# A change to a kernel

A Trainium2 kernel in raw Bass. Each change is traced through the code before it is run; then its result is given, and at the end why.

## The inputs

From the reference program:

~~~python
kernel_name = 'mk_early_fusion_d1_tok_img256_r4_0afba8'
~~~

The reference program's inputs, by name, type and shape:

~~~text
x: float32 [16, 1, 224, 224]
txt: float32 [16, 32, 64]
L0_tok_pe_w: float32 [64, 1, 4, 4]
L0_tok_pe_b: float32 [64]
L0_tok_pe_ng: float32 [64]
L0_tok_pe_nb: float32 [64]
L0_tok_n1g: float32 [2, 64]
L0_tok_n1b: float32 [2, 64]
L0_tok_qkv_w: float32 [2, 192, 64]
L0_tok_qkv_b: float32 [2, 192]
L0_tok_rpb: float32 [2, 169, 8]
L0_tok_proj_w: float32 [2, 64, 64]
L0_tok_proj_b: float32 [2, 64]
L0_tok_n2g: float32 [2, 64]
L0_tok_n2b: float32 [2, 64]
L0_tok_w1: float32 [2, 256, 64]
L0_tok_b1: float32 [2, 256]
L0_tok_w2: float32 [2, 64, 256]
L0_tok_b2: float32 [2, 64]
L0_attn_ln_g: float32 [64]
L0_attn_ln_b: float32 [64]
L0_attn_fwd_w_ih: float32 [192, 64]
L0_attn_fwd_w_hh: float32 [192, 64]
L0_attn_fwd_b_ih: float32 [192]
L0_attn_fwd_b_hh: float32 [192]
L0_attn_rev_w_ih: float32 [192, 64]
L0_attn_rev_w_hh: float32 [192, 64]
L0_attn_rev_b_ih: float32 [192]
L0_attn_rev_b_hh: float32 [192]
L0_attn_gate_w: float32 [64, 128]
L0_attn_gate_b: float32 [64]
L0_attn_out_w: float32 [64, 64]
L0_attn_out_b: float32 [64]
L0_ffn_router_w: float32 [8, 64]
L0_ffn_w1: float32 [8, 64, 64]
L0_ffn_b1: float32 [8, 64]
L0_ffn_w2: float32 [8, 64, 64]
L0_ffn_b2: float32 [8, 64]
~~~

## The kernel

This version passes the check below. Parts that the changes do not touch are left out, as marked.

~~~python
import concourse.bass as bass
from concourse import mybir
from contextlib import ExitStack
F32 = mybir.dt.float32
F16 = mybir.dt.float16
I32 = mybir.dt.int32
ACT = mybir.ActivationFunctionType
ALU = mybir.AluOpType
AX = mybir.AxisListType
NIMG, HB, C = 16, 8, 64
WS, GRID = 7, 56
SHIFT = WS // 2
NTOK = GRID * GRID
NTXT = 32
S = NTOK + NTXT
NW = GRID // WS
SC = WS * GRID
WT = WS * WS
NH, HD = 8, 8
KP = 64
EPS = 1e-5
LN_EXP = "natural_log_exp_and_others"
N1G, N1B, N2G, N2B, QB, KB, VB, PB, B2, B1 = range(10)
LV = 13
PEB, PEG, PENB = 2 * LV, 2 * LV + 1, 2 * LV + 2
NVEC = 2 * LV + 3
WQ, WK, WV, WP, W1, W2 = 0, 1, 2, 3, 4, 8
LW = 12
def swin(nc, patches, wts, pew, vec, rpb, amask, hmask, consts, tok1, tok2):
    with ExitStack() as ctx:
        def sb(name, shape, dt=F32):
            return ctx.enter_context(nc.sbuf_tensor(name, shape, dt))
        def banks(name, n):
            return ctx.enter_context(nc.psum_tensor(name, [128, n, 512] if n > 1 else [128, 512], F32))
        def sem(name):
            return ctx.enter_context(nc.semaphore(name))
# ... lines 37 to 50 left out
        hm, hm4 = sb("hm", [128, NH]), sb("hm4", [128, 4])
# ... lines 52 to 56 left out
        VS = 4 * 48
# ... lines 58 to 61 left out
        R = 4
        HW = 2 * NH
# ... lines 64 to 70 left out
        P, FR, BK = banks("P", 2), banks("FR", 2), banks("BK", 2)
        T, O = banks("T", 1), banks("O", 1)
        F = [FR[:, u] for u in (0, 1)]
        B = [BK[:, u] for u in (0, 1)]
# ... lines 75 to 99 left out
        up_done, gelu_done, down_done = sem("up_done"), sem("gelu_done"), sem("down_done")
        block = ctx.enter_context(nc.Block())
        STEPS = 4
        EXP_LAG, AV_LAG = 1, 3
        NSTR = 64
        NR = 4
        NT = NSTR // NR
        def exists(t, r):
            return not isinstance(t, int) or 0 <= t * NR + r < NSTR
# ... lines 109 to 123 left out
        def natural(t):
            return t.rearrange("p (r w c) -> p w r c", r=WS, c=WS)
        def windows(t):
            return t.rearrange("p (w r c) -> p w r c", r=WS, c=WS)
        def rows(t, c0, c1):
            return t.rearrange("p (r g) -> p r g", g=GRID)[:, :, c0:c1]
# ... lines 130 to 136 left out
            def ends(layer, s, image):
                base = image * NTOK
                if layer == 0:
                    return ((base + s * SC, 0, SC),)
                head = (WS - SHIFT) * GRID
                a = base + s * SC + SHIFT * GRID
                wraps = isinstance(s, int) and s == NW - 1
                return (a, 0, head), (base if wraps else a + head, head, SC)
            def load(layer, s, image):
                src, dst, on = ((patches, px[image % 4], px_loaded[image % 4]) if layer == 0 else
                                (tok1, x[image % 4], x_loaded[image % 4]))
                for at, c0, c1 in ends(layer, s, image):
                    sp.dma_start(dst[:, c0:c1], src[:, bass.ds(at, c1 - c0)]).then_inc(on, 16)
            def store(layer, s, image):
                for at, c0, c1 in ends(layer, s, image):
                    sp.dma_start((tok2 if layer else tok1)[:, bass.ds(at, c1 - c0)],
                                 xo[image % 2][:, c0:c1]).then_inc(stored[layer][image % 2], 16)
# ... lines 154 to 182 left out
        def _(pe):
# ... lines 184 to 199 left out
            W = {}
            def transposes(n, k, wi):
                m = n + k - AV_LAG
                pe.wait_ge(probs, m + 1)
                if not isinstance(m, int) or 2 * m + wi > 0:
                    pe.wait_ge(pt_kept, 2 * m + wi)
                for j in range(4):
                    at = (j // 2) * NH + wi * 4 + 2 * (j % 2)
                    last = nc.tensor.transpose(T[:, j * 128:(j + 1) * 128],
                                               pn[(k - AV_LAG) % R][:, at:at + 2, :].rearrange("p h k -> p (h k)"), ident[:])
                last.then_inc(transposed, 1)
            def early(layer, t, r, k):
# ... lines 212 to 221 left out
                if k == 1 and exists(t, r - 2):
                    pe.wait_ge(normed["2"], g - 1)
                    for a in (0, 1):
                        mm(B[a][:, 0:SC], w_up[half[a], layer, 0, :], b_xn[half[a], :], start=True, stop=True).then_inc(up_done, 1)
                if k == 2:
                    if exists(t, r - 2):
                        pe.wait_ge(gelu_done, (g - 2) * 4 + 2)
                        for a in (0, 1):
                            mm(B[a][:, 0:SC], w_up[half[a], layer, 1, :], b_xn[half[a], :], start=True, stop=True).then_inc(up_done, 1)
                    if exists(t, r + 1):
                        pe.wait_ge(squared["1"], g + 2)
# ... lines 233 to 265 left out
            def values(g):
                for i in range(NW):
                    for e in (0, 1):
                        for a in (0, 1):
                            wv = W[WV][half[a], half[a]].rearrange("p (j e d) -> p j e d", j=4, e=2)
                            last = mm(F[a][64 * e:64 * e + KP, 32 * i:32 * i + 32], f_xn[half[a], i * WT:i * WT + KP], wv[:, :, e, :],
                                      start=True, stop=True)
                last.then_inc(v_done, 1)
# ... lines 274 to 323 left out
        def _(act):
            A = nc.scalar.activation
            act.wait_ge(consts_ready, 1)
            act.preload_act_table_set(LN_EXP)
            def rstd(k, at, var, ln, rs):
                act.wait_ge(var_ready[k], at)
                A(ln[:], var[:, 0:SC], ACT.Ln, bias=eps[:]).then_inc(log_ready[k], 1)
                act.wait_ge(log_ready[k], at)
                A(rs[:], ln[:], ACT.Exp, scale=-0.5).then_inc(rstd_ready[k], 1)
            def body(layer, t, r):
                g = layer * NSTR + t * NR + r
                n = g * STEPS
                back, front = exists(t, r - 2), exists(t, r + 1)
                def exp(k):
                    if exists(t, r + (k - EXP_LAG) // STEPS):
                        act.wait_ge(shifted, n + k - EXP_LAG + 1)
                        A(ex[(k - EXP_LAG) % R][:], s2[(k - EXP_LAG) % R][:], ACT.Exp).then_inc(exps, 1)
                def keep(k, i):
                    m = n + k - AV_LAG
                    if exists(t, r + (k - AV_LAG) // STEPS):
                        act.wait_ge(transposed, 2 * m + i + 1)
                        if i == 0 and (not isinstance(m, int) or m > 1):
                            act.wait_ge(attended, m - 1)
                        A(pt[(k - AV_LAG) % 2][i][:].rearrange("p j (a c) -> p (j a) c", a=2)[:, :, 0:WT],
                          T[:].rearrange("p (x c) -> p x c", c=64)[:, :, 0:WT], ACT.Copy).then_inc(pt_kept, 1)
                def gelu(p):
                    for a in (0, 1):
                        act.wait_ge(up_done, (g - 2) * 4 + 2 * p + a + 1)
                        A(gh[:, a, p, :], B[a][:, 0:SC], ACT.Gelu, bias=vu[:, layer, p:p + 1]).then_inc(gelu_done, 1)
                exp(0)
# ... lines 354 to 387 left out
                if front:
                    act.wait_ge(q_done, g + 2)
                    A(q[(r + 1) % 2][:, :, 0:WT], F[0][:, 0:SC].rearrange("p (w t) -> p w t", t=WT),
                      ACT.Identity, bias=vf[:, layer, 0:1], scale=float(HD) ** -0.5).then_inc(q_kept, 1)
                    act.wait_ge(k_done, g + 2)
                    A(ks[(r + 1) % 2][:], F[1][:, 0:SC], ACT.Identity, bias=vf[:, layer, 1:2]).then_inc(k_kept, 1)
# ... lines 394 to 403 left out
        def _(pool):
            TT = nc.gpsimd.tensor_tensor
# ... lines 406 to 422 left out
        def _(dve):
            V = nc.vector
# ... lines 425 to 462 left out
                def blockdiag(k):
                    s, u = (k % STEPS), r + k // STEPS
                    if s == 0:
                        dve.wait_ge(k_kept, g + k // STEPS + 1)
                    V.tensor_tensor(kbd[s % 2][:],
                                    ks[u % 2][:, 2 * s * WT:2 * (s + 1) * WT].rearrange("p (i t) -> p i t", t=WT)
                                    .unsqueeze(2).broadcast_to([128, 2, 4, WT]),
                                    hm4[:].unsqueeze(1).unsqueeze(3).broadcast_to([128, 2, 4, WT]), ALU.mult).then_inc(kbd_ready, 1)
                def add(k):
                    if not exists(t, r):
                        return
                    split = lambda b: b.rearrange("p (g c) -> p g c", g=2).unsqueeze(2).broadcast_to([128, 2, 2, 4 * WT])
                    if layer == 0:
                        bias = split(rpb_l[:, 0, :])
                    else:
                        c = 2 if isinstance(l, int) and l >= NSTR - HB else 0
                        bias = (am[:, c:c + 2, :].rearrange("p i (g c) -> p g i c", g=2) if k == STEPS - 1 else split(am[:, c, :]))
                    dve.wait_ge(scores, n + k + 1)
                    V.tensor_tensor(s1[k % R][:].rearrange("p (g i h) k -> p g i (h k)", g=2, i=2),
                                    P[:, :, 0:NH * WT].rearrange("p g (i c) -> p g i c", i=2), bias, ALU.add).then_inc(biased, 1)
                def peak(k):
                    if exists(t, r):
                        dve.wait_ge(biased, n + k + 1)
                        V.tensor_reduce(mx[k % R][:], s1[k % R][:], AX.X, ALU.max).then_inc(max_ready, 1)
                def total(k):
                    j, i = n + k - EXP_LAG, (k - EXP_LAG) % R
                    if exists(t, r + (k - EXP_LAG) // STEPS):
                        dve.wait_ge(exps, j + 1)
                        V.tensor_reduce(sm[i][:], ex[i][:], AX.X, ALU.add).then_inc(sum_ready, 1)
                        dve.wait_ge(sum_ready, j + 1)
                        V.reciprocal(rc[i][:], sm[i][:]).then_inc(rcp_ready, 1)
# ... lines 494 to 543 left out
ROW = GRID * HB
HSCALE = 4096.0
WSCALE = 256.0
T8 = 8
NBLK = S // T8
LATER = {}
def prepare(nc, consts, tok, txt, xparts, resid):
    turned_parts = [nc.dram_tensor(k, (128, HB * S), F16, kind="Internal").ap() for k in ("x_hi_turned", "x_lo_turned")]
    LATER.update(turned_parts=turned_parts)
    Q = 4
    with ExitStack() as ctx:
        def sb(name, shape, dt=F32):
            return ctx.enter_context(nc.sbuf_tensor("b_" + name, shape, dt))
        def sem(name):
            return ctx.enter_context(nc.semaphore("b_" + name))
# ... lines 559 to 563 left out
        G = [ctx.enter_context(nc.psum_tensor(f"b_G{u}", [128, 512], F32)) for u in range(Q)]
        O = [ctx.enter_context(nc.psum_tensor(f"b_O{u}", [128, 512], F32)) for u in range(Q)]
# ... lines 566 to 571 left out
        def tiles(eng, body):
            with nc.Fori(0, GRID // Q, engines=[eng.engine], hint_back_edge=True) as n:
                body(n, range(Q), GRID)
            body(GRID // Q, (0,), NTXT)
        def by_image(t, nt):
            return t[:, 0:HB * nt].rearrange("p (b t) -> p t b", t=nt)
        def by_token(t, nt):
            return t[:, 0:HB * nt].rearrange("p (t b) -> p t b", b=HB)
# ... lines 580 to 584 left out
            def load(tile, u, nt):
                src = rows[:, :, bass.ds(tile * GRID, nt)] if nt == GRID else txt.rearrange("p (b t) -> p b t", b=HB)
                sp.dma_start(x[u][:, 0:HB * nt].rearrange("p (b t) -> p b t", b=HB), src).then_inc(loaded[u], 16)
            def store(tile, u, nt):
                sp.wait_ge(done, tile + 1)
                at = bass.ds(tile * ROW, HB * nt)
                for dst, t in ((xparts[0], xa[u]), (xparts[1], xb[u]), (resid, res[u])):
                    sp.dma_start(dst[:, at], t[:, 0:HB * nt]).then_inc(stored[u], 16)
            def store_turned(tile, u, nt):
                sp.wait_ge(turned, tile + 1)
                at = bass.ds(tile * ROW, HB * nt)
                for dst, t in ((turned_parts[0], xat[u]), (turned_parts[1], xbt[u])):
                    sp.dma_start(dst[:, at], t[:, 0:HB * nt]).then_inc(stored[u], 16)
# ... lines 598 to 614 left out
        def _(pe):
            pe.wait_ge(consts_loaded, 32)
            def body(n, us, nt):
                m, w = n * Q, HB * nt
                for u in us:
                    pe.wait_ge(loaded[u], 16 * n + 16)
                    nc.tensor.matmul(G[u][:, 0:w], center[:], x[u][:, 0:w], start=True, stop=True).then_inc(centered, 1)
                for u in us:
                    pe.wait_ge(squared, m + u + 1)
                    nc.tensor.matmul(O[u][:, 0:w], mean[:], sq[u][:, 0:w], start=True, stop=True).then_inc(var_ready, 1)
            tiles(pe, body)
        @block.scalar
        def _(act):
            A = nc.scalar.activation
            act.wait_ge(ready, 1)
            act.preload_act_table_set(LN_EXP)
            def turn(n, u, nt):
                act.wait_ge(done, n * Q + u + 1)
                act.wait_ge(stored[u], n * 80 + 1)
                for t, src in ((xat[u], xa[u]), (xbt[u], xb[u])):
                    blocks = lambda x: x[:, 0:HB * nt].rearrange("p (n t b) -> p n t b", t=T8, b=HB)
                    last = A(blocks(t), blocks(src)[:, :, ::-1, :], ACT.Copy)
                last.then_inc(turned, 1)
            def body(n, us, nt):
# ... lines 639 to 644 left out
                for u in us:
                    act.wait_ge(var_ready, m + u + 1)
                    A(l1[u][:, 0:w], O[u][:, 0:w], ACT.Ln, bias=eps[:, 0:1])
                    A(l2[u][:, 0:w], O[u][:, 0:w], ACT.Ln, bias=eps[:, 1:2], scale=1.0 + EPS).then_inc(logs, 1)
                    act.wait_ge(logs, m + u + 1)
                    A(r1[u][:, 0:w], l1[u][:, 0:w], ACT.Exp, scale=-0.5)
                    A(r2[u][:, 0:w], l2[u][:, 0:w], ACT.Exp, scale=-0.5).then_inc(rstd, 1)
            body(0, range(Q), GRID)
            with nc.Fori(0, GRID // Q - 1, engines=[act.engine], hint_back_edge=True) as n:
# ... lines 654 to 660 left out
        def _(dve):
            V = nc.vector
# ... lines 663 to 682 left out
def gru(nc, consts, wih, whh, gvec, xparts, hist):
    LATER.update(wih=wih, whh=whh, gvec=gvec, xparts=xparts)
NE = 8
NP = NE // 2
IT = 2 * T8
NIT = S // IT
TILES = NIT // 2
FIRST = TILES + 1
TC = IT * NIMG
MV_OB, MV_GB, MV_B1 = 0, 1, 2
AT_GATE, AT_GATED, AT_MIX, AT_SUM, AT_CENTER, AT_SQUARE, AT_KEEP_CENTERED, AT_MEAN = 4, 6, 9, 10, 12, 14, 15, 17
AT_DIFFER, AT_VAR, AT_GUESS, AT_NEWTON, AT_RESCALE, AT_NEWTON_2, AT_NORM = 5, 18, 19, 19, 23, 24, 26
AT_ROUTE, AT_KEEP, AT_RANK, AT_CHOOSE, AT_BASE, AT_SHARE, AT_COMB = 29, 30, 30, 34, 38, 39, 39
AT_TURN, AT_CT, AT_SPLIT, AT_B2 = 40, 42, 43, 48
AT_UP = (47, 51, 55, 59)
WEIGH, DOWN = (1, 2), 3
AT_OUT = 63
MAGIC = float(0x5F1FFFF9)
FIRST_NEWTON, NEWTON = (-0.703952253, 0.703952253 * 2.38924456), (-0.5, 1.5)
YSCALE = HSCALE * WSCALE
GELU_SET = "gelu_and_others"
def mixture(nc, consts, gru_w, out_w, router, wexp, b2w, sel_c, mvec, low_c, rank_c, hist, resid, out):
    recur(nc, consts, hist, LATER["wih"], LATER["whh"], LATER["gvec"], LATER["xparts"], gru_w, out_w, router, wexp, b2w, sel_c,
          mvec, low_c, rank_c, resid, out)
def recur(nc, consts, hist, wih, whh, gvec, xparts, gru_w, out_w, router, wexp, b2w, sel_c, mvec, low_c, rank_c, resid, out):
    B, T = NIMG, T8
    with ExitStack() as ctx:
        def sb(name, shape, dt=F32):
            return ctx.enter_context(nc.sbuf_tensor("g_" + name, shape, dt))
        def mb(name, shape, dt=F32):
            return ctx.enter_context(nc.sbuf_tensor("m_" + name, shape, dt))
        def bank(name):
            return ctx.enter_context(nc.psum_tensor(name, [128, 512], F32))
        def sem(name):
            return ctx.enter_context(nc.semaphore(name))
# ... lines 718 to 720 left out
        ident = sb("ident", [128, 128])
        ident_s = sb("ident_s", [128, 128], F16)
        bias = sb("bias", [128, 4])
        gb = vecs[:, 1:8]
        wi_f = sb("wi_f", [128, 2, 3, C])
        wi1, wi2 = (sb(k, [128, 3, 2, C], F16) for k in ("wi1", "wi2"))
        wh1, wh2, wz1, wz2 = (sb(k, [128, 3, 128], F16) for k in ("wh1", "wh2", "wz1", "wz2"))
        bias_w, bias_at = sb("bias_w", [64, 128], F16), sb("bias_at", [64, 512], F16)
        x = sb("x", [128, 2, 2, 2, T, HB], F16)
        h = sb("h", [128, 2, 2, T, HB])
        zero = sb("zero", [128, B], F16)
        rz, pre_n = sb("rz", [128, 2, B, 2]), sb("pre_n", [128, B, 2])
        n_, omz, zh, zn = (sb(k, [128, B]) for k in ("n", "omz", "zh", "zn"))
        half_s = sb("half_s", [128, 1])
        zh1, zh2, zn1, zn2 = (sb(k, [128, B], F16) for k in ("zh1", "zh2", "zn1", "zn2"))
        center, mean = mb("center", [128, 128]), mb("mean", [128, 128])
        gf, gr = mb("gf", [128, 128]), mb("gr", [128, 128])
        ow, rw = mb("ow", [128, 128]), mb("rw", [128, 2 * NE])
        w_up, w_dn = mb("w_up", [128, NP, 2, C]), mb("w_dn", [128, NP, C])
        w_up1, w_up2 = mb("w_up1", [128, NP, 2, C], F16), mb("w_up2", [128, NP, 2, C], F16)
        bw, sel = mb("bw", [2 * NE, 128]), mb("sel", [2 * NE, NE, 128])
        bw1, bw2 = mb("bw1", [48, 128], F16), mb("bw2", [48, 128], F16)
        sel16 = mb("sel16", [48, NP, 2, 128], F16)
        mv, low, rank_at = mb("mv", [128, 10]), mb("low", [128, NE, NE]), mb("rank_at", [128, NE])
        eps, newton = mb("eps", [128, 1]), mb("newton", [128, 2])
        vs = [mb(f"vs{k}", [128, 2 * IT * HB]) for k in (0, 1)]
        b1 = mb("b1", [128, NP])
        fw, rv, res = mb("fw", [128, 2, IT, HB]), mb("rv", [128, 2, IT, HB]), mb("res", [128, 2, IT * HB])
        gate, dif, both, mix, sq, cen, var, rs, nw = (mb(k, [128, 2 * IT * HB]) for k in ("gate", "dif", "both", "mix", "sq", "cen", "var", "rs", "nw"))
        xn, base, h2 = ([mb(f"{k}{u}", [128, 2 * IT * HB]) for u in (0, 1)] for k in ("xn", "base", "h2"))
        xn1, xn2 = ([mb(f"{k}{u}", [128, 2 * IT * HB], F16) for u in (0, 1)] for k in ("xn1_", "xn2_"))
        NG = 4
        lg, lc, two_l, less, share, part, rank, chosen, comb = (
            mb(k, [128, NG, NE]) for k in ("lg", "lc", "two_l", "less", "share", "part", "rank", "chosen", "comb"))
        beat, lead = mb("beat", [128, NG, NE, NE]), mb("lead", [128, NG, NE, NE])
        lsum = mb("lsum", [128, NG])
        TW = 2 * IT * HB
        cs = [mb(f"cs{u}", [48, TW], F16) for u in (0, 1)]
        hg, hm = ([mb(f"{k}{a}", [128, TW]) for a in (0, 1)] for k in ("hg", "hm"))
        y = mb("y", [128, 2, IT * HB])
        G = [bank("g_G0"), bank("g_G1")]
        RZ = [g[:, 0:2 * T * B].rearrange("p (g t b) -> p g t b", g=2, t=T) for g in G]
        NX = [g[:, 2 * T * B:].rearrange("p (t b e) -> p t b e", t=T, e=2) for g in G]
        A_, B_, W, Y = (bank("m_" + k) for k in "ABWY")
        U = [bank("m_U0"), bank("m_U1")]
        weights_loaded, bias_products, link, ready = sem("g_weights_loaded"), sem("g_bias_products"), sem("g_link"), sem("g_ready")
        bias_ready = sem("g_bias_ready")
        x_loaded = [sem("g_x_loaded0"), sem("g_x_loaded1")]
        h_stored, h_ready = [sem("g_h_stored0"), sem("g_h_stored1")], sem("g_h_ready")
        projected = sem("g_projected")
        gates_ready, rz_ready = sem("g_gates_ready"), sem("g_rz_ready")
        pre_n_ready, n_ready = sem("g_pre_n_ready"), sem("g_n_ready")
        zh_ready, zh1_ready, zh2_ready, zn1_ready, zn2_ready, zn_ready = (
            sem("g_" + k) for k in ("zh_ready", "zh1_ready", "zh2_ready", "zn1_ready", "zn2_ready", "zn_ready"))
        shifted, loaded, stored = sem("m_shifted"), sem("m_loaded"), sem("m_stored")
        names = ("gate_done gated differ parted blended mixed summed centered squared cen_kept var_ready var_kept var_scaled var_rescaled guessed newton normed rounded halved based routed "
                 "logits_kept beat_ready beat_upper leads ranks_4 ranks_2 rank_ready chosen_ready kept sum_4 sum_2 kept_sum less_other shared comb_part comb_ready comb_t "
                 "comb_kept comb_split up_done spread gelu_done weighted down_done done").split()
        on = {k: sem("m_" + k) for k in names}
        block = ctx.enter_context(nc.Block())
        flat = lambda t: t.rearrange("p a b -> p (a b)")
        def due(i, at, j):
            if at % IT != j:
                return None
            n = i - FIRST - at // IT
            return n if not isinstance(n, int) or 0 <= n < TILES else None
        def parity(at, odd):
            return (odd + FIRST + at // IT) % 2
        def at_most(n):
            return min(n, TILES) if isinstance(n, int) else n
        def iterations(eng, body):
            def pairs(first, last):
                with nc.Fori(0, (last - first) // 2, engines=[eng.engine], hint_back_edge=True) as k:
                    for u in (0, 1):
                        body(2 * k + (first + u), (first + u) % 2, first > FIRST)
            body(0, 0, False)
            pairs(1, FIRST - 1)
            for i in range(FIRST - 1, FIRST + 4):
                body(i, i % 2, True)
            pairs(FIRST + 4, NIT - 2)
            for i in range(NIT - 2, NIT + 4):
                body(i, i % 2, True)
        def steps(i):
            return range(IT) if not isinstance(i, int) or i < NIT else ()
        @block.sync
        def _(sp):
# ... lines 807 to 809 left out
            def load_x(k, u):
                for p in (0, 1):
                    for d, src, at in ((0, xparts[p], k), (1, LATER["turned_parts"][p], NBLK - 1 - k)):
                        sp.dma_start(x[C * d:C * d + C, u, p].rearrange("c a t b -> c a (t b)"),
                                     src.rearrange("(a c) s -> c a s", a=2)[:, :, bass.ds(at * (T * HB), T * HB)])\
                            .then_inc(x_loaded[u], 16)
# ... lines 816 to 832 left out
            def load_tile(i, fresh):
                for b in (0, 1):
                    if not fresh:
                        k = NIT - 1 - i if b else i
                        sp.dma_start(res[:, b], resid[:, bass.ds(k * (2 * half), 2 * half)]).then_inc(loaded, 16)
                    for a in (0, 1):
                        r = slice(C * a, C * a + C)
                        for t, d in ((fw, 0), (rv, 1)):
                            if (b == d) == fresh:
                                k = i if fresh else NIT - 1 - i
                                sp.dma_start(flat(t[r, b]), parts[C * d:C * d + C, a, bass.ds(k * (2 * half), 2 * half)])\
                                    .then_inc(loaded, 16)
            def store_tile(n):
                i = n + FIRST - 1
                for b in (0, 1):
                    k = NIT - 1 - i if b else i
                    sp.dma_start(out[:, bass.ds(k * (2 * half), 2 * half)], y[:, b]).then_inc(stored, 16)
            def body(i, odd, live):
                new = due(i + 1, 0, 0) if live else None
                for u in (0, 1) if steps(i) else ():
# ... lines 853 to 881 left out
        PROJ = [(g, w, p) for g in range(3) for w, p in ((wi1, 0), (wi2, 0), (wi1, 1))]
        PROJ_AT = [range(0), range(0, 1), range(1, 2), range(2, 3), range(3, 4), range(4, 5), range(5, 7), range(7, 9)]
        @block.tensor
        def _(pe):
            def mm(dst, a, b, start=False):
                return nc.tensor.matmul(dst, a, b, start=start, stop=True, skip_group_check=True)
            pe.wait_ge(weights_loaded, 4 * 16)
# ... lines 889 to 892 left out
            pe.wait_ge(bias_ready, 1)
            nc.tensor.transpose(B_[0:4, 0:128], bias[:], ident[:]).then_inc(bias_products, 1)
            pe.wait_ge(ready, 1)
            def set_biases(u):
                mm(G[u][:], bias_w[:], bias_at[:], start=True)
            def project(u, i):
                g, w, p = PROJ[i]
                dst = RZ[u][:, g] if g < 2 else NX[u][:, :, :, 1]
                return mm(dst.rearrange("p t (a b) -> p a t b", a=2), w[:, g].rearrange("p d c -> p (d c)"), x[:, u, p])
            def state(part, w1, w2, u, j, last=False):
                twice = part[:].unsqueeze(2).broadcast_to([128, B, 2])
                for g, dst, src in ((2, NX[u][:, j], twice), (0, RZ[u][:, 0, j], part[:]), (1, RZ[u][:, 1, j], part[:])):
                    for w in (w1, w2):
                        if w is not None:
                            m = mm(dst, w[:, g, :], src)
                if last:
                    m.then_inc(gates_ready, 1)
# ... lines 910 to 914 left out
            def recurrence(i, jj):
# ... lines 916 to 928 left out
                if more or j < T - 1:
# ... lines 930 to 933 left out
                    state(zh2, wz1, None, *to)
                    pe.wait_ge(zn1_ready, s + 1)
                    state(zn1, wh1, wh2, *to)
                    pe.wait_ge(zn2_ready, s + 1)
# ... lines 938 to 940 left out
            def mixture(i, odd, j):
                def mm(dst, a, b, start=True, stop=True):
                    return nc.tensor.matmul(dst, a, b, start=start, stop=stop, skip_group_check=True)
# ... lines 944 to 955 left out
                if n is not None:
                    pe.wait_ge(on["blended"], n + 1)
                    mm(A_[:, 0:TW], ow[:], mix[:]).then_inc(on["mixed"], 1)
                n = due(i, AT_CENTER, j)
                if n is not None:
                    pe.wait_ge(on["summed"], n + 1)
                    if not (isinstance(n, int) and n < 2):
                        pe.wait_ge(on["comb_split"], n - 1)
                    mm(B_[:, 0:TW], center[:], h2[parity(AT_CENTER, odd)][:]).then_inc(on["centered"], 1)
                n = due(i, AT_MEAN, j)
                if n is not None:
                    pe.wait_ge(on["squared"], n + 1)
                    if not (isinstance(n, int) and n == 0):
                        pe.wait_ge(on["logits_kept"], n)
                    mm(A_[:, 0:TW], mean[:], sq[:]).then_inc(on["var_ready"], 1)
                n = due(i, AT_ROUTE, j)
                if n is not None:
                    pe.wait_ge(on["normed"], n + 1)
                    pe.wait_ge(on["summed"], at_most(n + 2))
                    for c in (0, 1):
                        last = mm(A_[:, TW + 2 * NE * c:TW + 2 * NE * c + 2 * NE], xn[parity(AT_ROUTE, odd)][:, 128 * c:128 * c + 128], rw[:])
                    last.then_inc(on["routed"], 1)
                for p in range(NP):
                    n = due(i, AT_UP[p], j)
                    if n is not None:
                        par = parity(AT_UP[p], odd)
                        if p == 0:
                            pe.wait_ge(on["halved"], n + 1)
                            pe.wait_ge(on["comb_split"], n + 1)
                        if p or not (isinstance(n, int) and n == 0):
                            pe.wait_ge(on["gelu_done"], n * NE + 2 * p)
                        for k, (w, v) in enumerate(((w_up1, xn1), (w_up2, xn1), (w_up1, xn2))):
                            for a in (0, 1):
                                last = mm(U[a][:, 0:TW], w[half[a], p].rearrange("p e c -> p (e c)"), v[par][half[a], :],
                                          start=k == 0, stop=k == 2)
                        last.then_inc(on["up_done"], 1)
                        if p or not (isinstance(n, int) and n == 0):
                            pe.wait_ge(on["weighted"], n * NE + 2 * p)
                        for a in (0, 1):
                            last = mm(W[:, TW * a:TW * a + TW], sel16[:, p, a, :], cs[par][:])
                        last.then_inc(on["spread"], 1)
                n = due(i, AT_TURN, j)
                if n is not None:
                    pe.wait_ge(on["comb_ready"], n + 1)
                    pe.wait_ge(on["cen_kept"], at_most(n + 2))
                    for c in (0, 1):
                        last = nc.tensor.transpose(B_[0:2 * NE, 128 * c:128 * c + 128],
                                                   comb[:, 2 * c:2 * c + 2, :].rearrange("p a b -> p (a b)"), ident[:])
                    last.then_inc(on["comb_t"], 1)
                n = due(i, AT_B2, j)
                if n is not None:
                    pe.wait_ge(on["comb_split"], n + 1)
                    if not (isinstance(n, int) and n == 0):
                        pe.wait_ge(on["done"], n)
                    mm(Y[:, 0:TW], bw1[:], cs[parity(AT_B2, odd)][:], stop=False)
                    mm(Y[:, 0:TW], bw2[:], cs[parity(AT_B2, odd)][:], start=False, stop=False)
                for p in range(NP):
                    n = due(i, AT_UP[p] + DOWN, j)
                    if n is not None:
                        pe.wait_ge(on["weighted"], n * NE + 2 * p + 2)
                        for a in (0, 1):
                            last = mm(Y[half[a], 0:TW], w_dn[:, p, :], hm[a][:], start=False, stop=p == NP - 1)
                        last.then_inc(on["down_done"], 1)
            def body(i, odd, live):
                for j in range(IT):
                    if steps(i):
                        recurrence(i, j)
                    if j == 0 and isinstance(i, int) and i == FIRST:
                        pe.wait_ge(ready, 4)
                    if live:
                        mixture(i, odd, j)
            iterations(pe, body)
        @block.scalar
        def _(act):
            A = nc.scalar.activation
            act.preload_act_table_set(GELU_SET)
            unscale = 1.0 / (HSCALE * WSCALE)
            def recurrence(i, jj):
                u, j = jj // T, jj % T
                s = (i * 2 + u) * T + j
                act.wait_ge(gates_ready, s + 1)
                A(rz[:, :, :, 1], RZ[u][:, :, j, :], ACT.Tanh, scale=0.5 * unscale).then_inc(rz_ready, 1)
                act.wait_ge(rz_ready, s + 1)
                A(omz[:], rz[:, 1, :, 1], ACT.Identity, scale=-0.5 * HSCALE, bias=half_s[:])
                act.wait_ge(pre_n_ready, s + 1)
                A(n_[:], pre_n[:, :, 1], ACT.Tanh, scale=unscale).then_inc(n_ready, 1)
            def mixture(i, odd, j):
                n = due(i, AT_VAR, j)
                if n is not None:
                    act.wait_ge(on["var_ready"], n + 1)
                    if not (isinstance(n, int) and n == 0):
                        act.wait_ge(on["guessed"], n)
                    A(var[:], A_[:, 0:TW], ACT.Identity, bias=eps[:]).then_inc(on["var_kept"], 1)
                n = due(i, AT_NEWTON, j)
                if n is not None:
                    act.wait_ge(on["var_kept"], n + 1)
                    if not (isinstance(n, int) and n == 0):
                        act.wait_ge(on["newton"], n * 8)
                    A(vs[0][:], var[:], ACT.Copy, scale=FIRST_NEWTON[0]).then_inc(on["var_scaled"], 1)
                n = due(i, AT_RESCALE, j)
                if n is not None:
                    A(vs[1][:], var[:], ACT.Copy, scale=NEWTON[0] * HSCALE).then_inc(on["var_rescaled"], 1)
                n = due(i, AT_SHARE, j)
                if n is not None:
                    act.wait_ge(on["less_other"], n + 1)
                    A(share[:], less[:], ACT.Tanh, scale=0.5).then_inc(on["shared"], 1)
                n = due(i, AT_GATED, j)
                if n is not None:
                    act.wait_ge(on["gate_done"], n + 1)
                    A(gate[:], A_[:, 0:TW], ACT.Tanh, scale=0.5 / HSCALE, bias=mv[:, MV_GB:MV_GB + 1]).then_inc(on["gated"], 1)
                n = due(i, AT_SQUARE, j)
                if n is not None:
                    act.wait_ge(on["centered"], n + 1)
                    A(sq[:], B_[:, 0:TW], ACT.Square).then_inc(on["squared"], 1)
                n = due(i, AT_KEEP_CENTERED, j)
                if n is not None:
                    if not (isinstance(n, int) and n == 0):
                        act.wait_ge(on["rounded"], n)
                    A(cen[:], B_[:, 0:TW], ACT.Copy).then_inc(on["cen_kept"], 1)
                n = due(i, AT_CT, j)
                if n is not None:
                    act.wait_ge(on["comb_t"], n + 1)
                    if not (isinstance(n, int) and n < 2):
                        act.wait_ge(on["spread"], (n - 1) * NP)
                    A(cs[parity(AT_CT, odd)][0:2 * NE], B_[0:2 * NE, 0:TW], ACT.Copy, scale=HSCALE).then_inc(on["comb_kept"], 1)
                for p in range(NP):
                    for a in (0, 1):
                        n = due(i, AT_UP[p] + WEIGH[a], j)
                        if n is not None:
                            act.wait_ge(on["up_done"], n * NP + p + 1)
                            if p or not (isinstance(n, int) and n == 0):
                                act.wait_ge(on["weighted"], n * NE + 2 * p - 1 + a)
                            A(hg[a][:], U[a][:, 0:TW], ACT.Gelu, bias=b1[:, p:p + 1], scale=1.0 / YSCALE).then_inc(on["gelu_done"], 1)
            def body(i, odd, live):
                for j in range(IT):
                    if steps(i):
                        recurrence(i, j)
                    if j == 0 and isinstance(i, int) and i == FIRST:
                        act.wait_ge(ready, 4)
                    if live:
                        mixture(i, odd, j)
            iterations(act, body)
        @block.vector
        def _(dve):
            V = nc.vector
            count = [1]
            def chain(op):
                count[0] += 1
                op.then_inc(link, 1)
                dve.wait_ge(link, count[0])
# ... lines 1106 to 1135 left out
            chain(V.tensor_copy(bias_w[0:4], B_[0:4, 0:128]))
            V.tensor_tensor(bias_w[32:36], B_[0:4, 0:128], bias_w[0:4], ALU.subtract).then_inc(ready, 1)
            def halves(t):
                return t.rearrange("p (a b) -> p a b", a=2)
            def recurrence(i, jj):
# ... lines 1141 to 1144 left out
                dve.wait_ge(rz_ready, s + 1)
                V.tensor_tensor_scan(pre_n[:].rearrange("p b e -> p (b e)"), rz[:, 0].rearrange("p b e -> p (b e)"),
                                     NX[u][:, j].rearrange("p b e -> p (b e)"), 0.0, ALU.mult, ALU.add)\
                    .then_inc(pre_n_ready, 1)
                if not (isinstance(s, int) and s == 0):
                    dve.wait_ge(h_ready, s)
                z = halves(rz[:, 1, :, 1])
                V.scalar_tensor_tensor(halves(zh1[:]), z, 1.0, before, ALU.add, ALU.mult).then_inc(zh1_ready, 1)
                V.scalar_tensor_tensor(halves(zh[:]), z, 1.0, before, ALU.add, ALU.mult).then_inc(zh_ready, 1)
                dve.wait_ge(zh_ready, s + 1)
                V.tensor_tensor(zh2[:], zh[:], zh1[:], ALU.subtract).then_inc(zh2_ready, 1)
                dve.wait_ge(n_ready, s + 1)
                V.tensor_tensor(zn1[:], n_[:], omz[:], ALU.mult).then_inc(zn1_ready, 1)
                V.tensor_tensor(zn[:], n_[:], omz[:], ALU.mult).then_inc(zn_ready, 1)
                dve.wait_ge(zn_ready, s + 1)
                V.tensor_tensor(zn2[:], zn[:], zn1[:], ALU.subtract).then_inc(zn2_ready, 1)
                if j == 0 and not (isinstance(i, int) and i == 0):
                    dve.wait_ge(h_stored[u], 16 * i)
                V.scalar_tensor_tensor(h[:, u, :, j], halves(zh[:]), 0.5, halves(zn[:]), ALU.mult, ALU.add).then_inc(h_ready, 1)
            def prepare():
                dve.wait_ge(shifted, 17 * 16)
                V.memset(eps[:], EPS)
                for k, c in enumerate((FIRST_NEWTON[1], NEWTON[1] * HSCALE)):
                    V.memset(newton[:, k:k + 1], c)
                for z in (*cs, sel16, bw1, bw2):
                    V.memset(z[:], 0.0)
                V.tensor_scalar(ow[:], ow[:], 0.5 / HSCALE, None, ALU.mult)
# ... lines 1172 to 1193 left out
            def mixture(i, odd, j):
                n = due(i, AT_KEEP, j)
                if n is not None:
                    dve.wait_ge(on["routed"], n + 1)
                    if not (isinstance(n, int) and n == 0):
                        dve.wait_ge(on["less_other"], n)
                    V.tensor_copy(lg[:].rearrange("p a b -> p (a b)"), A_[:, TW:TW + NG * NE]).then_inc(on["logits_kept"], 1)
                n = due(i, AT_SUM, j)
                if n is not None:
# ... lines 1203 to 1232 left out
                if n is not None:
                    dve.wait_ge(on["normed"], n + 1)
                    if not (isinstance(n, int) and n < 2):
                        dve.wait_ge(on["done"], n - 1)
                    par = parity(AT_BASE, odd)
                    V.scalar_tensor_tensor(base[par][:], xn[par][:], 1.0 / HSCALE, h2[par][:], ALU.mult, ALU.add).then_inc(on["based"], 1)
                for p in range(NP):
                    for a in (0, 1):
                        n = due(i, AT_UP[p] + WEIGH[a], j)
                        if n is not None:
                            dve.wait_ge(on["spread"], n * NP + p + 1)
                            dve.wait_ge(on["gelu_done"], n * NE + 2 * p + a + 1)
                            if p or not (isinstance(n, int) and n == 0):
                                dve.wait_ge(on["down_done"], n * NP + p)
                            V.tensor_tensor(hm[a][:], hg[a][:], W[:, TW * a:TW * a + TW], ALU.mult).then_inc(on["weighted"], 1)
                n = due(i, AT_OUT, j)
                if n is not None:
                    dve.wait_ge(on["down_done"], (n + 1) * NP)
                    if not (isinstance(n, int) and n == 0):
                        dve.wait_ge(stored, n * 32)
                    V.scalar_tensor_tensor(flat(y[:]), Y[:, 0:TW], 1.0 / YSCALE, base[parity(AT_OUT, odd)][:], ALU.mult, ALU.add)\
                        .then_inc(on["done"], 1)
            def body(i, odd, live):
                for j in range(IT):
                    if steps(i):
                        recurrence(i, j)
                    if j == 0 and isinstance(i, int) and i == FIRST - 1:
                        prepare()
                    if live:
                        mixture(i, odd, j)
            iterations(dve, body)
        @block.gpsimd
        def _(pool):
            P = nc.gpsimd
            in_blocks = lambda t: t[:].rearrange("p (b t i) -> p b t i", b=2, t=IT)
            def mixture(i, odd, j):
                n = due(i, AT_RANK, j)
                if n is not None:
# ... lines 1271 to 1308 left out
                for k, at in enumerate((AT_NEWTON, AT_NEWTON_2)):
                    n = due(i, at, j)
                    if n is not None:
# ... lines 1312 to 1318 left out
                        pool.wait_ge(on["newton"], c + 2)
                        P.tensor_tensor(nw[:], nw[:], newton[:, k:1 + k].broadcast_to([128, TW]), ALU.add).then_inc(on["newton"], 1)
                        pool.wait_ge(on["newton"], c + 3)
                        P.tensor_tensor(rs[:], rs[:], nw[:], ALU.mult).then_inc(on["newton"], 1)
                        pool.wait_ge(on["newton"], c + 4)
                n = due(i, AT_NORM, j)
                if n is not None:
                    par = parity(AT_NORM, odd)
                    pool.wait_ge(on["cen_kept"], n + 1)
                    if not (isinstance(n, int) and n < 2):
                        pool.wait_ge(on["based"], n - 1)
                    P.tensor_tensor(xn[par][:], cen[:], rs[:], ALU.mult).then_inc(on["normed"], 1)
                    if not (isinstance(n, int) and n < 2):
                        pool.wait_ge(on["up_done"], (n - 1) * NP)
                    P.tensor_tensor(xn1[par][:], cen[:], rs[:], ALU.mult).then_inc(on["rounded"], 1)
                    pool.wait_ge(on["normed"], n + 1)
                    pool.wait_ge(on["rounded"], n + 1)
                    P.tensor_tensor(xn2[par][:], xn[par][:], xn1[par][:], ALU.subtract).then_inc(on["halved"], 1)
                n = due(i, AT_GATED, j)
                if n is not None:
# ... lines 1339 to 1342 left out
                    P.tensor_tensor(mix[:], gate[:], both[:], ALU.add).then_inc(on["blended"], 1)
            def body(i, odd):
                for j in range(IT):
                    mixture(i, odd, j)
# ... lines 1347 to 1353 left out
def _halves(a):
    return a.reshape((2, HB) + a.shape[1:])
def _dup(a):
    import numpy as np
    return np.concatenate([a, a], 0)
def _diag(a):
    import numpy as np
    z = np.zeros((2, a.shape[0], 2, a.shape[1]), a.dtype)
    z[0, :, 0], z[1, :, 1] = a, a
    return z.reshape(2 * a.shape[0], 2 * a.shape[1])
# ... lines 1364 to 1384 left out
    def rows(t):
        z = np.zeros((2, KP, NH * WT), f)
        z[:, :WT] = t.reshape(WT, -1)
        return z.reshape(128, -1)
# ... lines 1389 to 1421 left out
    after = (e[None] > e[:, None]).astype(f)
# ... lines 1423 to 1426 left out
def program(nc, a, out):
    dram = lambda name, cols, dt=F32: nc.dram_tensor(name, (128, cols), dt, kind="Internal").ap()
    tok1, tok2 = dram("tok1", HB * NTOK), dram("tok2", HB * NTOK)
    xparts = (dram("x_hi", HB * S, F16), dram("x_lo", HB * S, F16))
    resid, hist = dram("resid", HB * S), dram("hist", NIMG * S)
    swin(nc, a["patches"], a["wts"], a["pew"], a["vec"], a["rpb"], a["amask"], a["hmask"], a["consts"], tok1, tok2)
    prepare(nc, a["consts"], tok2, a["txt"], xparts, resid)
    gru(nc, a["consts"], a["wih"], a["whh"], a["gvec"], xparts, hist)
    mixture(nc, a["consts"], a["gru_w"], a["out_w"], a["router"], a["wexp"], a["b2w"], a["sel_c"], a["mvec"], a["low_c"],
            a["rank_c"], hist, resid, out)
def kernel(**inputs):
# ... lines 1438 to 1444 left out
    aps = {k: nc.dram_tensor(k, v.shape, mybir.dt.from_np(v.dtype), kind="ExternalInput").ap() for k, v in arrays.items()}
    out = nc.dram_tensor("out", (128, HB * S), F32, kind="ExternalOutput").ap()
# ... lines 1447 to 1450 left out
~~~

## The check

Each version is built for the chip and then run in the instruction-level simulator with its race detector on. The run must end, and the outputs must be finite and agree with the reference within bounds. A version can fail by a data race, a semaphore race, a deadlock, NaN or inf, wrong values, a read of memory that it has not written, or a refusal by the build. The simulator fills memory that was never written with NaN and refuses most reads of bytes that still belong to an earlier tile.

## Change 1, to the kernel above

~~~diff
--- before.py
+++ after.py
@@ -730,7 +730,7 @@
         h = sb("h", [128, 2, 2, T, HB])
         zero = sb("zero", [128, B], F16)
         rz, pre_n = sb("rz", [128, 2, B, 2]), sb("pre_n", [128, B, 2])
-        n_, omz, zh, zn = (sb(k, [128, B]) for k in ("n", "omz", "zh", "zn"))
+        omz, zh, zn = (sb(k, [128, B]) for k in ("omz", "zh", "zn"))
         half_s = sb("half_s", [128, 1])
         zh1, zh2, zn1, zn2 = (sb(k, [128, B], F16) for k in ("zh1", "zh2", "zn1", "zn2"))
         center, mean = mb("center", [128, 128]), mb("mean", [128, 128])
@@ -740,7 +740,7 @@
         w_up1, w_up2 = mb("w_up1", [128, NP, 2, C], F16), mb("w_up2", [128, NP, 2, C], F16)
         bw, sel = mb("bw", [2 * NE, 128]), mb("sel", [2 * NE, NE, 128])
         bw1, bw2 = mb("bw1", [48, 128], F16), mb("bw2", [48, 128], F16)
-        sel16 = mb("sel16", [48, NP, 2, 128], F16)
+        sel16 = mb("sel16", [128, NP, 2, 128], F16)
         mv, low, rank_at = mb("mv", [128, 10]), mb("low", [128, NE, NE]), mb("rank_at", [128, NE])
         eps, newton = mb("eps", [128, 1]), mb("newton", [128, 2])
         vs = [mb(f"vs{k}", [128, 2 * IT * HB]) for k in (0, 1)]
@@ -755,14 +755,16 @@
         beat, lead = mb("beat", [128, NG, NE, NE]), mb("lead", [128, NG, NE, NE])
         lsum = mb("lsum", [128, NG])
         TW = 2 * IT * HB
-        cs = [mb(f"cs{u}", [48, TW], F16) for u in (0, 1)]
+        cs = [mb(f"cs{u}", [128, TW], F16) for u in (0, 1)]
         hg, hm = ([mb(f"{k}{a}", [128, TW]) for a in (0, 1)] for k in ("hg", "hm"))
         y = mb("y", [128, 2, IT * HB])
         G = [bank("g_G0"), bank("g_G1")]
         RZ = [g[:, 0:2 * T * B].rearrange("p (g t b) -> p g t b", g=2, t=T) for g in G]
         NX = [g[:, 2 * T * B:].rearrange("p (t b e) -> p t b e", t=T, e=2) for g in G]
-        A_, B_, W, Y = (bank("m_" + k) for k in "ABWY")
+        n_ = bank("g_N")[:, 0:B]
+        A_, B_, Y = (bank("m_" + k) for k in "ABY")
         U = [bank("m_U0"), bank("m_U1")]
+        W = [u[:, TW:2 * TW] for u in U]
         weights_loaded, bias_products, link, ready = sem("g_weights_loaded"), sem("g_bias_products"), sem("g_link"), sem("g_ready")
         bias_ready = sem("g_bias_ready")
         x_loaded = [sem("g_x_loaded0"), sem("g_x_loaded1")]
@@ -984,15 +986,14 @@
                             pe.wait_ge(on["comb_split"], n + 1)
                         if p or not (isinstance(n, int) and n == 0):
                             pe.wait_ge(on["gelu_done"], n * NE + 2 * p)
+                            pe.wait_ge(on["weighted"], n * NE + 2 * p)
                         for k, (w, v) in enumerate(((w_up1, xn1), (w_up2, xn1), (w_up1, xn2))):
                             for a in (0, 1):
                                 last = mm(U[a][:, 0:TW], w[half[a], p].rearrange("p e c -> p (e c)"), v[par][half[a], :],
                                           start=k == 0, stop=k == 2)
                         last.then_inc(on["up_done"], 1)
-                        if p or not (isinstance(n, int) and n == 0):
-                            pe.wait_ge(on["weighted"], n * NE + 2 * p)
                         for a in (0, 1):
-                            last = mm(W[:, TW * a:TW * a + TW], sel16[:, p, a, :], cs[par][:])
+                            last = mm(W[a], sel16[:, p, a, :], cs[par][:])
                         last.then_inc(on["spread"], 1)
                 n = due(i, AT_TURN, j)
                 if n is not None:
@@ -1007,8 +1008,8 @@
                     pe.wait_ge(on["comb_split"], n + 1)
                     if not (isinstance(n, int) and n == 0):
                         pe.wait_ge(on["done"], n)
-                    mm(Y[:, 0:TW], bw1[:], cs[parity(AT_B2, odd)][:], stop=False)
-                    mm(Y[:, 0:TW], bw2[:], cs[parity(AT_B2, odd)][:], start=False, stop=False)
+                    mm(Y[:, 0:TW], bw1[:], cs[parity(AT_B2, odd)][0:48], stop=False)
+                    mm(Y[:, 0:TW], bw2[:], cs[parity(AT_B2, odd)][0:48], start=False, stop=False)
                 for p in range(NP):
                     n = due(i, AT_UP[p] + DOWN, j)
                     if n is not None:
@@ -1038,7 +1039,7 @@
                 act.wait_ge(rz_ready, s + 1)
                 A(omz[:], rz[:, 1, :, 1], ACT.Identity, scale=-0.5 * HSCALE, bias=half_s[:])
                 act.wait_ge(pre_n_ready, s + 1)
-                A(n_[:], pre_n[:, :, 1], ACT.Tanh, scale=unscale).then_inc(n_ready, 1)
+                A(n_, pre_n[:, :, 1], ACT.Tanh, scale=unscale).then_inc(n_ready, 1)
             def mixture(i, odd, j):
                 n = due(i, AT_VAR, j)
                 if n is not None:
@@ -1154,8 +1155,8 @@
                 dve.wait_ge(zh_ready, s + 1)
                 V.tensor_tensor(zh2[:], zh[:], zh1[:], ALU.subtract).then_inc(zh2_ready, 1)
                 dve.wait_ge(n_ready, s + 1)
-                V.tensor_tensor(zn1[:], n_[:], omz[:], ALU.mult).then_inc(zn1_ready, 1)
-                V.tensor_tensor(zn[:], n_[:], omz[:], ALU.mult).then_inc(zn_ready, 1)
+                V.tensor_tensor(zn1[:], n_, omz[:], ALU.mult).then_inc(zn1_ready, 1)
+                V.tensor_tensor(zn[:], n_, omz[:], ALU.mult).then_inc(zn_ready, 1)
                 dve.wait_ge(zn_ready, s + 1)
                 V.tensor_tensor(zn2[:], zn[:], zn1[:], ALU.subtract).then_inc(zn2_ready, 1)
                 if j == 0 and not (isinstance(i, int) and i == 0):
@@ -1244,7 +1245,7 @@
                             dve.wait_ge(on["gelu_done"], n * NE + 2 * p + a + 1)
                             if p or not (isinstance(n, int) and n == 0):
                                 dve.wait_ge(on["down_done"], n * NP + p)
-                            V.tensor_tensor(hm[a][:], hg[a][:], W[:, TW * a:TW * a + TW], ALU.mult).then_inc(on["weighted"], 1)
+                            V.tensor_tensor(hm[a][:], hg[a][:], W[a], ALU.mult).then_inc(on["weighted"], 1)
                 n = due(i, AT_OUT, j)
                 if n is not None:
                     dve.wait_ge(on["down_done"], (n + 1) * NP)
~~~

### Trace

1. The diff, in order.
 - `n_` leaves SBUF. `zh`, `omz` and `zn` stay.
 - `sel16` grows from 48 to 128 partitions.
 - `cs[u]` grows from 48 to 128 partitions.
 - `n_` becomes `bank("g_N")[:, 0:B]`. Bank `m_W` goes, and `W[a]` becomes `U[a][:, TW:2*TW]`.
 - PE: the wait on `weighted` moves before the up matmuls, and the spread matmuls write `W[a]`.
 - PE, `AT_B2`: `cs` is sliced `[0:48]`.
 - ACT: Tanh writes the PSUM `n_`.
 - DVE: `zn1` and `zn` read the PSUM `n_`.
 - DVE: the weighing reads `W[a]`.

2. Bank count. `G` takes 2, `g_N` 1, `A_, B_, Y` 3 and `U` 2, which makes 8. Each is 2 KiB and PSUM has 8 banks, so they fit. TW = 2*16*8 = 256, so `U[a]` uses bytes 0..1023 for the up product and 1024..2047 for `W[a]`. The range ends exactly at the bank end.

3. SBUF. A 48-partition tensor already reserves its bytes on all 128 partitions, so the widening costs nothing per partition, and `n_` frees 64 bytes.

4. Are rows 48..127 of `cs` and `sel16` written before the K=128 matmul? `for z in (*cs, sel16, bw1, bw2): V.memset(z[:], 0.0)` covers the full tensors under the same names. It runs in DVE's `prepare()` at i = FIRST-1. PE's `wait_ge(ready, 4)` at i = FIRST precedes the first spread at i = FIRST+2, j = 15. The later increments of `ready` are in left-out lines, but the memsets sit in the same unchanged place. The extra rows contribute 0*0, so values are kept.

5. `AT_B2` shapes: `bw1` is [48,128] and `cs[...][0:48]` is [48,256]. The contraction lengths agree at 48.

6. `n_` in PSUM. ACT writes fp32, which is a 4-byte dtype. DVE's `V.tensor_tensor(zn1[:], n_, omz[:])` has one PSUM input, since `omz` is in SBUF. The weighing has `hg` in SBUF and `W[a]` in PSUM, also one. For reuse at step s+1, ACT's Tanh waits for `pre_n_ready` s+2. DVE increments that after its own `wait_ge(zn_ready, s + 1)`, so the reader `zn` is complete, and `zn1` ran before it on the strict FIFO. No other printed line touches bank `g_N`.

7. Does the moved wait deadlock? For n=0, p=1 (step 51) it asks `weighted` >= 2. Those come at steps 48 and 49 and need `spread` >= 1 and `gelu_done` >= 1, 2, both fed by PE's step 47. For n=1, p=0 it asks 8, reached at tile 0's step 61, while tile 1's up is at tile-0 step 63. The weighings for p=3 need `down_done` 3, issued at step 58. At the last tile's p=3 (offset 59) the ask is n*8+6, reached at offset 57. No cycle appears.

8. Accumulation bits. In `U[a]` the three up matmuls run start, middle, stop. The spread matmul then starts with `start=True` in the same bank, clearing bits but not data. The up group is finished, so its sum stays. The next p starts the bank again after `weighted`, when `W[a]` has been consumed. Values survive.

9. Row tiles. `U[1]` is written from rows 64..127, so a 48-row spread would have come from another row tile into the same bank. At K=128 the spread spans all rows, so the pair of disjoint row tiles is avoided.

10. DVE against ACT in the shared banks. Weighing a=0 reads bank U0 after `gelu_done` n*NE+2p+1, so Gelu a=0 is finished. Gelu a=1 may still run, but in bank U1. Weighing a=1 waits for count +2. Against the next up matmuls, PE waits for `weighted` n*NE+2p and `gelu_done` of the same value. These pairs are ordered.

11. What orders PE's spread write against ACT's Gelu read of the same bank? PE has `last.then_inc(on["up_done"], 1)` and then immediately `last = mm(W[a], sel16[:, p, a, :], cs[par][:])`, with no wait between. ACT has `act.wait_ge(on["up_done"], n * NP + p + 1)`, then `A(hg[a][:], U[a][:, 0:TW], ACT.Gelu, ...)`. Take n=0, p=0: `up_done` becomes 1, ACT may read bank U0, and PE is free to write columns 256..511 of bank U0. ACT never waits on `spread` for the current p. Its only `spread` wait is in `AT_CT`, for (n-1)*NP, an older tile. PE's `gelu_done` wait before the spread is for the previous p, value 0 here.

12. Could the recurrence close it? Gelu a=0 sits one step later, after ACT's recurrence of that step. That recurrence waits for `gates_ready` s+1. The printed `state` calls in PE's recurrence of the step before consume `zn1_ready`, `zn2_ready` s+1 and feed the next step, so the signal comes before PE's mixture with the spread. Some of these lines are left out. The tail settles it without them: the last tile n = TILES-1 does its up work at i = FIRST+TILES-1+2 = 2*TILES+2 = NIT+2, where `steps(i)` is `()`. No recurrence runs on PE or ACT there. ACT sits at the `up_done` wait and starts Gelu as soon as it passes, while PE streams two 256-column spread matmuls, the first into bank U0.

13. Do disjoint columns save it? The Trainium skill's PSUM page says a TensorE write and a ScalarE read in the same bank and quadrant at once collide even at different addresses, with wrong data for the reader and an error. Both accesses cover all 128 partitions, so every quadrant is shared. Before the change `W` had its own bank, so this pair did not meet. For a=1 the same holds in bank U1 in the tail, less tightly because Gelu a=0 comes first.

14. Weighing. Shapes, operands, initial contents, bits and waits hold. The fault is the unordered spread write beside the Gelu read in bank U0 (and, in the tail, U1), open at every p and practically overlapping in the last tile's tail. No value fault or hang is met earlier. The expected failure is a PSUM bank conflict reported as a race; the remaining doubt is whether a disjoint-column pair in one bank is reported.

Verdict before the run: it fails with a data race (chance of passing: 14 in 100).

### Result

The version failed with a data race.

~~~text
PsumBankConflict: PSUM bank conflict (core 0): Activation READ(m_U0) and the earlier PE WRITE(m_U0) both use PSUM bank 6, partitions 0-31, and nothing orders them: the earlier instruction is PE instruction #54433 and engine Activation is only synchronized with PE instructions through #54432.
Prior Instruction I-37712 :  PE Matmult out=[dt.float32@m_U0_set+256:[[512, 128], [1, 256]]] in=[dt.float16@m_cs0_set:[[256, 128], [1, 256]], dt.float16@m_sel16_set:[[1024, 128], [1, 128]]] start_tensor_calc=True stop_tensor_calc=True tile_size=(128, 128) tile_position=(0, 0) 
Current Instruction I-41153 : ACT Activation wait:S[m_up_done]>=1 out=[dt.float32@m_hg0_set:[[256, 128], [1, 256]]] in=[dt.float32@m_U0_set:[[512, 128], [1, 256]], dt.float32@m_b1_set:[[4, 128], [1, 1]], 0.00000095367431640625, 0] func=ActivationFunctionType.Gelu  update:S[m_gelu_done]++1
~~~

## Trying a fix

Step 11 found it: PE #54433 is the first spread matmul, writing `m_U0_set+256` in bank 6; the Gelu reads `m_U0` after `m_up_done`>=1, which covers only #54432. Gelu must wait for `spread`; holding PE for Gelu, which follows ACT's next recurrence, could close a cycle.

~~~diff
--- before.py
+++ after.py
@@ -1084,5 +1084,5 @@
                         n = due(i, AT_UP[p] + WEIGH[a], j)
                         if n is not None:
-                            act.wait_ge(on["up_done"], n * NP + p + 1)
+                            act.wait_ge(on["spread"], n * NP + p + 1)
                             if p or not (isinstance(n, int) and n == 0):
                                 act.wait_ge(on["weighted"], n * NE + 2 * p - 1 + a)
~~~

`spread` rises once per p, after both spread matmuls, and PE order puts the up matmuls before it, so one count covers both banks. The next p already waits for `gelu_done` and `weighted`. PE needs no Gelu of the same p before its spread, so no new cycle appears. Pool still uses `up_done`. The remaining risk is a hidden fault in the shared banks or in the left-out lines around `g_N`. Chance of passing: 88 in 100.

The patched version passed the check.

The passing run bears out the cause. The patch cures the fault: both spread matmuls of a p are complete before either Gelu starts. For bank U0 that is slightly more order than needed, since one count also covers the write to U1. It gives up the overlap of Gelu with the spread matmuls and keeps the whole change. No other printed place shows the same slip. The patched version was not run on a chip.

## Why change 1 failed

The rule that decides the case goes by bank and partitions, not by bytes: a TensorE write and a ScalarE read of one bank need an order even at disjoint columns. The kernel before the change gave `W` its own bank, which Gelu never read. The Trainium skill's PSUM page says that such a meeting raises an error and that the reader mostly gets wrong data. A run on a chip would meet it whenever the two overlap in time (not run).

The trace in hindsight. The forecast of the trace was right. Step 11 decided it, and step 13 supplied the bank rule. Two small errors. Step 11's "value 0 here" is wrong: at n = 0, p = 0 the guard skips the `gelu_done` wait altogether. Step 12's up work at NIT+2 holds only for p = 0 (offset 47); p = 1 to 3 (offsets 51, 55, 59) and the Gelu at offset 48 fall at i = NIT+3, where `steps(i)` is also `()`. Step 12's account of the recurrence leaned partly on left-out lines, and step 9 on the unprinted definition of `half`. The message settles the question of step 12 and the doubt of step 14: the pair is unordered at `up_done` >= 1, and disjoint columns are reported. The patched version's pass bears out step 7 on deadlock, also with Gelu waiting for `spread`.

To carry over. When a change moves a matmul output into the unused columns of another tile's PSUM bank, check every other engine's access to that bank, in the 32-partition quadrants written, against the new write, especially a reader released by a semaphore that is incremented before the write is issued.
